# A change to a kernel

A Trainium2 kernel in raw Bass. Each change is traced through the code before it is run; then its result is given, and at the end why.

## The inputs

From the reference program:

~~~python
kernel_name = 'mk_recurrent_d1_jaxref_r4_863e00'
~~~

The reference program's inputs, by name, type and shape:

~~~text
L0_attn_src: float32 [4, 2048, 256]
L0_attn_Wq: float32 [256, 1024]
L0_attn_bq: float32 [1024]
L0_attn_Wk: float32 [256, 1024]
L0_attn_bk: float32 [1024]
L0_attn_Wv: float32 [256, 1024]
L0_attn_bv: float32 [1024]
L0_attn_Wo: float32 [1024, 256]
L0_attn_bo: float32 [256]
L0_attn_W1: float32 [256, 1024]
L0_attn_b1: float32 [1024]
L0_attn_W2: float32 [1024, 256]
L0_attn_b2: float32 [256]
L0_attn_g1: float32 [256]
L0_attn_be1: float32 [256]
L0_attn_g2: float32 [256]
L0_attn_be2: float32 [256]
L0_ffn_w_gate: float32 [704, 256]
L0_ffn_w_up: float32 [704, 256]
L0_ffn_w_down: float32 [256, 704]
~~~

## The kernel

This version passes the check below. Parts that the changes do not touch are left out, as marked.

~~~python
import numpy as np
import concourse.bass as bass
from concourse import mybir
from contextlib import ExitStack
F32 = mybir.dt.float32
F32R = mybir.dt.float32r
ALU = mybir.AluOpType
ACT = mybir.ActivationFunctionType
AX = mybir.AxisListType
NT = 64
NG = NT // 4
D = 256
# ... lines 13 to 19 left out
HALF = 352
# ... lines 21 to 23 left out
GU_ORDER = (((0, 1), "GU"), ((0, 0), "GU"), ((1, 0), "GU"), ((1, 1), "GU"), ((2, 1), "GU"), ((2, 0), "GU"), ((3, 0), "GU"), ((3, 1), "GU"))
GQ_LIST = [k for k, bank in GU_ORDER if bank == "QH"]
GU_LIST = [k for k, bank in GU_ORDER if bank == "GU"]
HU_ORDER = [k for k, _ in GU_ORDER]
SIGNALS = (
# ... lines 29 to 33 left out
    "xqT", "q", "guG", "guQ", "hT", "dw", "dn", "zs", "at", "f", "h", "x1T",
    "qr", "qe", "th", "hqc", "xqc", "xqTh", "hTh", "zc", "zh", "gth", "x1Th", "ge", "geh", "xn", "lnan", "lnbn",
    "sel", "Q", "hu", "hh", "hmx", "hsc", "hrd", "xmx", "xsc", "xrd", "xqTl", "hTl", "zi", "zd", "zq", "zl", "gb",
# ... lines 37 to 43 left out
    def wait_ge(self, sem, n):
        if n > self.seen.get(sem.name, 0):
            self.seen[sem.name] = n
            self.e.wait_ge(sem, n)
# ... lines 48 to 57 left out
def gate_up_rows(c):
    rows = []
    for t in range(*CHUNKS[c]):
        at = t * 128
        while at < t * 128 + 128:
# ... lines 63 to 65 left out
            last = rows[-1] if rows else None
            if n == 128 and last and last[3] == 128 and last[4] == s % 2 and last[5] + 128 * last[1] == row:
                rows[-1] = (last[0], last[1] + 1) + last[2:]
            else:
                rows.append((t, 1, at % 128, n, s % 2, row))
            at += n
    return rows
def build(nc, src, Wq, bq, Wk, bk, Wv, bv, Wo, bo, W1, b1, W2, b2, g1, be1, g2, be2,
# ... lines 74 to 79 left out
    ks_dram = nc.dram_tensor("ks_scratch", [NB, 128, 256], F32, kind="Internal").ap()
    ctx = ExitStack()
    with ctx:
        S = {n: ctx.enter_context(nc.semaphore("s_" + n)) for n in SIGNALS}
        def pb(name, cols):
            return ctx.enter_context(nc.psum_tensor(name, [128, cols], F32))
        QH, AC, GU = pb("QH", 1024), pb("AC", 1024), pb("GU", 1024)
        TT, DN = pb("TT", 512), pb("DN", 512)
        def sb(name, shape, dt=F32, scope=ctx):
            return scope.enter_context(nc.sbuf_tensor(name, shape, dt))
        sb("before_weights", [128, 24])
        wqh, wql = sb("wqh", [128, 2, 1024], F32R), sb("wql", [128, 2, 1024], F32R)
        w1h, w1l = sb("w1h", [128, 2, 1024], F32R), sb("w1l", [128, 2, 1024], F32R)
        w2h, w2l = sb("w2h", [128, 8, D], F32R), sb("w2l", [128, 8, D], F32R)
        wgh, wgl = sb("wgh", [128, 2, 1408], F32R), sb("wgl", [128, 2, 1408], F32R)
        wdh, wdl = sb("wdh", [128, 6, D], F32R), sb("wdl", [128, 5, D], F32R)
        sb("after_weights", [128, 8])
        V = ExitStack()
        am_w, sn_w, rs_w = ([sb(f"{n}{i}", [128, 88], F32, V) for i in range(3)] for n in ("am_w", "sn_w", "rs_w"))
        V.close()
        vec = {n: sb("v_" + n, [128, D]) for n in ("bo", "g1", "be1", "b2", "g2", "be2")}
        cols = sb("cols", [128, 12])
        g1c, be1c, b1c = cols[:, 0:2], cols[:, 2:4], cols[:, 4:12]
        ident = sb("ident", [128, 128])
        neg1 = sb("neg1", [128, 1])
        nhalf, eps4, neg4 = (sb(n, [128, 4]) for n in ("nhalf", "eps4", "neg4"))
        rstd, nmr = sb("rstd", [128, NT]), sb("nmr", [128, NT])
        C = ExitStack()
        rawc, vrows = sb("rawc", [128, 1408], F32, C), sb("vrows", [12, 128], F32, C)
        C.close()
        Xb0, XN = sb("xb0", [128, 4, D]), sb("XN", [128, 4, D])
        am_x, sn_x, rs_x = ([sb(f"{n}{i}", [128, 32]) for i in range(2)] for n in ("am_x", "sn_x", "rs_x"))
        A1 = ExitStack()
        raw = sb("raw", [128, 2816], F32, A1)
        wkh, wkl = sb("wkh", [128, 2, 1024], F32R, A1), sb("wkl", [128, 2, 1024], F32R, A1)
        Ex = sb("ex", [128, 1024], F32, A1)
        K_alt = sb("kah", [128, 1024], F32R, A1), sb("kal", [128, 1024], F32R, A1)
        X = [sb(f"xa{i}", [128, 4, D], F32, A1) for i in range(3)]
        U = [sb(f"u{i}", [128, 1024], F32, A1) for i in range(2)]
        Kh, Kl = sb("kh", [128, 1024], F32R, A1), sb("kl", [128, 1024], F32R, A1)
        xth = [sb(f"xth{i}", [128, 2, D], F32R, A1) for i in range(2)]
        xtl = [sb(f"xtl{i}", [128, 2, D], F32R, A1) for i in range(2)]
        xnh = [sb(f"xnh{i}", [128, D], F32R, A1) for i in range(2)]
        xnl = [sb(f"xnl{i}", [128, D], F32R, A1) for i in range(2)]
        mv = sb("mv", [128, NT, 2], F32, A1)
        bst = sb("bst", [128, 4, 6], F32, A1)
        vtm, nmA = sb("vtm", [128, 4], F32, A1), sb("nmA", [128, 4], F32, A1)
        A1.close()
        xnTh, xnTl = sb("xnTh", [128, 2, 512], F32R), sb("xnTl", [128, 2, 512], F32R)
        xa = sb("xa", [128, 512])
        dn_s, zhi = sb("dn_s", [128, 128]), sb("zhi", [128, 128], F32R)
        zd = sb("zd", [128, 512], F32R)
        sel, sel16, sg = sb("sel", [128, 8, 128], F32R), sb("sel16", [128, 16]), sb("sg", [128, 2])
        am_h = [sb(f"am_h{i}", [128, 44]) for i in range(2)]
        sn_h, rs_h = ([sb(f"{n}{i}", [128, 44]) for i in range(2)] for n in ("sn_h", "rs_h"))
        XC = sb("xc", [128, 512])
        HC = sb("hc", [128, 704])
        xqh, xql = sb("xqh", [128, 2, D], F32R), sb("xql", [128, 2, D], F32R)
        Q32 = sb("Q32", [128, 8, 512])
        EG = [sb(f"eg{i}", [128, 512]) for i in range(2)]
        HB = [sb(f"hb{i}", [128, 768]) for i in range(3)]
        bs, mvb = ({k: sb(n + k, [128, 4, w]) for k in ("lna", "lnb")} for n, w in (("bs", 6), ("mvb", 2)))
        vt, rsb = ({k: sb(n + k, [128, 4]) for k in ("lna", "lnb")} for n in ("vt", "rsb"))
        nm, nmb = sb("nm", [128, 4]), sb("nmb", [128, 4])
        ksB = sb("ksB", [128, 256])
        Mh, Ml = sb("Mh", [128, 8, D], F32R), sb("Ml", [128, 8, D], F32R)
        Xb = [Xb0, sb("xb1", [128, 4, D])]
        sb("main_rest", [128, 682])
        A2 = ExitStack()
        wv_s, wo_s = sb("wv_s", [128, 2, 1024], F32, A2), sb("wo_s", [128, 8, D], F32, A2)
        gt = sb("gt", [128, 2, 1024], F32, A2)
        wk_row, wv_row = gt[:, 0, :], gt[:, 1, :]
        wq_row = wk_row
        rawd = raw[:, 0:1408]
        ksum = sb("ksum", [128, 8], F32, A2)
        ksA = sb("ksA", [128, 256], F32, A2)
        kvt = sb("kvt", [128, 8, 128], F32, A2)
        mhl = [[sb(f"m{p}{i}", [128, 2 * D], F32R, A2) for p in "hl"] for i in range(4)]
        A2.close()
        x1 = [sb(f"x1{i}", [128, 4, D]) for i in range(2)]
        xTh, xTl = sb("xTh", [128, 2, 512], F32R), sb("xTl", [128, 2, 512], F32R)
        Gb = sb("Gb", [128, 4, D])
        RH = [sb(f"rh{i}", [128, 512], F32R) for i in range(4)]
        RL = [sb(f"rl{i}", [128, 512], F32R) for i in range(4)]
        hqh, hql = sb("hqh", [128, 6, 128], F32R), sb("hql", [128, 6, 128], F32R)
        rw3 = raw[:].rearrange("p (t k) -> p t k", k=D)
        rd3 = rawd.rearrange("p (t k) -> p t k", t=2)
        raw2 = raw[:, 0:2048]
        def k_buf(i):
            return (K_alt[0][:], K_alt[1][:]) if i % 2 else (Kh[:], Kl[:])
        def weight_turn(n):
            if n < 6:
                c, kt = n // 2, n % 2
                t0, t1 = CHUNKS[c]
                src_l = [rw3[:, t, kt * 128:(kt + 1) * 128] for t in range(t0, t1)]
                return src_l, 128, wgh[:, kt, t0 * 128:t1 * 128], wgl[:, kt, t0 * 128:t1 * 128]
            kt = n - 6
            return [rd3[:, t, min(kt * 128, 576):min(kt * 128, 576) + 128] for t in range(2)], 128, wdh[:, kt, :], wdl[:, kt, :] if kt < 5 else None
        def quant_w(k):
            if k == 3:
                return rawd, rawc[:], 88
            t0, t1 = CHUNKS[k]
            nb = (t1 - t0) * 16
            return raw[:, t0 * D:t1 * D], rawc[:, 0:nb * 16], nb
        def m_buf(b, r):
            return mhl[r][0][:], mhl[r][1][:]
        def kv_bank(b, hf):
            return AC[:, 0:512] if b == NB - 1 and hf else DN[:]
        def m_bank(b, r):
            return (DN[:], AC[:, 512:1024], AC[:, 0:512], DN[:])[r] if b == NB - 1 else DN[:]
        def blocks(v):
            return v.rearrange("p (n k) -> p n k", k=16)
        def spread(v, nb):
            return v.unsqueeze(2).broadcast_to([128, nb, 16])
        turn_at = {13: 0, 15: 1, 17: 2, 18: 3, 29: 4, 32: 5, 33: 6, 43: 7, 45: 8, 46: 9, 47: 10, 49: 11}
        quant_at = {9: 0, 11: 1, 18: 2, 27: 3}
        scale_at = {10: 0, 11: 1, 18: 2, 27: 3}
        c_at = {12: 0, 14: 1, 20: 2, 30: 3}
        up_at = {12: 0, 14: 1, 21: 2, 30: 3}
        down_at = {12: 0, 15: 1, 22: 2, 31: 3}
        in_at = {10: 0, 12: 1, 19: 2, 27: 3}
        out_at = {12: 0, 16: 1, 23: 2, 31: 3}
        rest_at = {3: 1, 6: 2, 8: 3}
        kv_at, m_at = {3: 0, 5: 1}, {6: 0, 7: 1, 9: 2, 10: 3}
        load_at = {0: 1, 4: 2, 6: 3}
        split_at = {3: 1, 6: 2, 7: 3}
        W_LATER = {1: (Wq, wqh, wql, 2), 2: (W1, w1h, w1l, 2), 3: (W2, w2h, w2l, 8)}
        WSL = (4, 6, 8, 10)
        WSH = (4, 6, 8, 9)
        def mst_done(k):
            b, r = k // 4, k % 4
            return S[f"m{r % 2}"], 32 * (2 * b + r // 2 + 1)
        def main_done(w):
            w.wait_ge(S["A_G"], 2 * NT)
# ... lines 214 to 243 left out
        def gu_bank(i, hf):
            return QH if (i % 4, hf) in GQ_LIST else GU
        def gu_done(i, hf):
            g, key = i // 4, (i % 4, hf)
            if key in GQ_LIST:
                return S["guQ"], len(GQ_LIST) * g + GQ_LIST.index(key) + 1
            return S["guG"], len(GU_LIST) * g + GU_LIST.index(key) + 1
        def gu_first(g, n):
            return [len(v) * g + max([k + 1 for k, (t, _) in enumerate(v) if t < n] + [0]) for v in (GU_LIST, GQ_LIST)]
        def hh_done(i, hf):
            return 8 * (i // 4) + HU_ORDER.index((i % 4, hf)) + 1
        block = ctx.enter_context(nc.Block())
        @block.sync
        def _(e):
# ... lines 258 to 310 left out
            for i in range(NT + 2):
# ... lines 312 to 349 left out
                if i == 8:
                    w.wait_ge(S["A_wsh"], WSH[3])
                    w.wait_ge(S["A_wsl"], WSL[3])
                    for c in range(3):
                        for t, nt, p, n, up, r in gate_up_rows(c):
                            rows = (wg, wu)[up][r:r + n * nt, :].rearrange("(t p) k -> p t k", p=n)
                            e.dma_start(rw3[p:p + n, t:t + nt, :], rows).then_inc(S[f"wgr{c}"], 16)
# ... lines 357 to 409 left out
        def _(e):
            w = Waits(e)
            def turn_x(pr):
# ... lines 413 to 418 left out
                for kt in range(2):
                    for t in range(2):
                        last = e.transpose(TT[:, kt * 256 + t * 128:kt * 256 + (t + 1) * 128],
                                           X[g % 3][:, t0 + t, kt * 128:(kt + 1) * 128], ident[:])
                last.then_inc(S["A_xT"], 1)
            def k_half(i, half):
# ... lines 425 to 432 left out
                for kt in range(2):
                    last = mm3(e, QH[:, c:c + 512], h[:, kt, o:o + 128], l[:, kt, o:o + 128],
                               wkh[:, kt, c:c + 512], wkl[:, kt, c:c + 512], kt == 0, kt == 1)
                last.then_inc(S["A_k"], 1)
            def g_half(i, half):
# ... lines 438 to 447 left out
                for kt, bank in ((0, AC), (1, GU)):
                    last = mm3(e, bank[:, c:c + 512], xnh[i % 2][:, kt * 128:(kt + 1) * 128],
                               xnl[i % 2][:, kt * 128:(kt + 1) * 128], kh[:, c:c + 512], kl[:, c:c + 512],
                               first, last_t)
                last.then_inc(S["A_G"], 1)
            def turn_cols():
                w.wait_ge(S["vec"], 48)
                w.wait_ge(S["cp"], 2)
                e.transpose(DN[:, 0:12], vrows[:], ident[0:12, 0:12]).then_inc(S["A_vT"], 1)
            def be1_w1():
                w.wait_ge(S["wraw"], 16)
                w.wait_ge(S["A_vc"], 1)
                for j in range(8):
                    for kt in range(2):
                        last = e.matmul(DN[:, j:j + 1], raw2[:, kt * 1024 + j * 128:kt * 1024 + (j + 1) * 128], be1c[:, kt:kt + 1],
                                        start=kt == 0, stop=kt == 1)
                last.then_inc(S["A_b1w"], 1)
            def turn_w(n):
                tiles, rows, _, _ = weight_turn(n)
# ... lines 467 to 471 left out
                for i, t in enumerate(tiles):
                    last = e.transpose(DN[0:rows, i * 128:(i + 1) * 128], t, ident[:])
                    if n == 11:
                        last = e.transpose(DN[0:64, i * 128:(i + 1) * 128], t[:, 64:128], ident[:])
                last.then_inc(S["A_wT"], 1)
            def kv_map(b, hf):
# ... lines 478 to 487 left out
                for j in range(4 * hf, 4 * hf + 4):
                    for kt in range(2):
                        for p in (0, 64):
                            ch = slice(j * 128 + p, j * 128 + p + 64)
                            o = (j % 4) * 128 + p
                            last = e.matmul(bank[p:p + 64, o:o + 64], wv_s[:, kt, ch], gt[:, kt, ch], start=kt == 0, stop=kt == 1,
                                            skip_group_check=True, tile_position=(0, p))
                last.then_inc(S["A_kv"], 1)
            def m_map(b, r):
                w.wait_ge(S["A_kvc"], 4 * b + 4)
                w.wait_ge(S["wv"], 96)
                if r and b < NB - 1:
                    w.wait_ge(S["A_ml"], 4 * b + r)
                if r == 3 and b == NB - 1:
                    w.wait_ge(S["A_ml"], 4 * b + 1)
                bank = m_bank(b, r)
                for j in (2 * r, 2 * r + 1):
                    last = e.matmul(bank[:, (j % 2) * D:(j % 2 + 1) * D], kvt[:, j, :], wo_s[:, j, :], start=True, stop=True)
                last.then_inc(S["A_M"], 1)
            def extra_pe(i):
                b, r = i // TB - 1, i % TB
                if i == 2:
                    turn_cols()
                if i == 5:
                    be1_w1()
                if i in turn_at:
                    turn_w(turn_at[i])
                if b >= 0 and r in kv_at:
                    kv_map(b, kv_at[r])
                if b >= 0 and r in m_at:
                    m_map(b, m_at[r])
            def turn_xq(g, pr):
                w.wait_ge(S["A_xTh"], NT // 2)
                w.wait_ge(S["A_xTl"], NT // 2)
                w.wait_ge(S["xout"], 2 * g + pr + 1)
                w.wait_ge(S["hTh"], 2 * (4 * g - 1 if pr == 0 else 4 * g))
                w.wait_ge(S["hTl"], 2 * (4 * g - 1 if pr == 0 else 4 * g))
                x = xa[:].rearrange("p (t d) -> p t d", t=2)
                for kt in range(2):
                    for t in range(2):
                        last = e.transpose(turn_dst(TT, kt, t), turn_src(x, 0, kt, t), ident[:])
                last.then_inc(S["xqT"], 1)
            def proj(j, wh, wl, xh, xl):
                for kt in range(2):
                    last = mm3(e, QH[:, (j % 2) * 512:(j % 2 + 1) * 512], wh[:, kt, j * 128:(j + 1) * 128],
                               wl[:, kt, j * 128:(j + 1) * 128], xh[:, kt, :], xl[:, kt, :], kt == 0, kt == 1)
                return last
            def q_proj(g, j):
                w.wait_ge(S["A_K"], 2 * NT)
                w.wait_ge(S["xtl"], 64 * (g + 1))
                w.wait_ge(S["A_wsh"], WSH[1])
                w.wait_ge(S["A_wsl"], WSL[1])
                if j >= 2:
                    w.wait_ge(S["Q"], 8 * g + j - 1)
                else:
                    w.wait_ge(S["geh"], 8 * (g - 1) + 7 + j)
                    w.wait_ge(S["gel"], 8 * (g - 1) + 7 + j)
                proj(j, wqh, wql, xnTh, xnTl).then_inc(S["q"], 1)
            def den_sums(g):
                w.wait_ge(S["A_ml"], 4 * NB)
                w.wait_ge(S["Q"], 8 * g + 8)
                w.wait_ge(S["mld"], 48 * (g // 4 + 1))
                w.wait_ge(S["gb"], 4 * (g - 1) + DN_TILE + 1)
                for j in range(8):
                    for t in range(4):
                        last = e.matmul(DN[t * 32:(t + 1) * 32, 256:384], ksB[:, j * 32:(j + 1) * 32], Q32[:, j, t * 128:(t + 1) * 128],
                                        start=j == 0, stop=j == 7, skip_group_check=True, tile_position=(0, t * 32))
                last.then_inc(S["dn"], 1)
            def z_spread(g, j):
                w.wait_ge(S["zd"], 4 * g + 4)
                w.wait_ge(S["sel"], 6)
                if j >= 2:
                    w.wait_ge(S["zh"], 8 * g + j - 1)
                    w.wait_ge(S["zl"], 8 * g + j - 1)
                elif GQ_LIST:
                    w.wait_ge(S["hh"], hh_done(4 * g + GQ_LIST[-1][0], GQ_LIST[-1][1]))
                else:
                    w.wait_ge(S["Q"], 8 * g + 8)
                e.matmul(QH[:, (j % 2) * 512:(j % 2 + 1) * 512], sel[:, j, :], zd[:], start=True, stop=True).then_inc(S["zs"], 1)
            def acc(j, wh, wl, tiles=range(4)):
                for t in tiles:
                    last = mm3(e, AC[:, t * D:(t + 1) * D], RH[j % 4][:, t * 128:(t + 1) * 128],
                               RL[j % 4][:, t * 128:(t + 1) * 128], wh[:, j, :], wl[:, j, :],
                               j == 0 and t % 2 == 0, j == 7, True)
                return last
            def at_step(g, j):
                w.wait_ge(S["A_gt0"], NB)
                w.wait_ge(S["A_ml"], 4 * NB)
                n = j + 1 if j < 6 else 8
                w.wait_ge(S["zh"], 8 * g + n)
                w.wait_ge(S["zl"], 8 * g + n)
                w.wait_ge(S["mld"], 48 * (g // 4 + 1))
                if g:
                    w.wait_ge(S["lnb"], 10 * (g - 1) + 2)
                if j < 6:
                    last = acc(j, Mh, Ml)
                else:
                    tiles = (0, 1) if j == 6 else (2, 3)
                    acc(6, Mh, Ml, tiles)
                    last = acc(7, Mh, Ml, tiles)
                last.then_inc(S["at"], 1)
            def f_step(g, j):
                w.wait_ge(S["geh"], 8 * g + j + 1)
                w.wait_ge(S["gel"], 8 * g + j + 1)
                w.wait_ge(S["A_wsh"], WSH[3])
                w.wait_ge(S["A_wsl"], WSL[3])
                w.wait_ge(S["lnan"], 4 * g + 4)
                if g < NG - 1 or j < 6:
                    last = acc(j, w2h, w2l)
                else:
                    w.wait_ge(S["geh"], 8 * g + 8)
                    w.wait_ge(S["gel"], 8 * g + 8)
                    tiles = (0, 1) if j == 6 else (2, 3)
                    acc(6, w2h, w2l, tiles)
                    last = acc(7, w2h, w2l, tiles)
                last.then_inc(S["f"], 1)
            def turn_x1(g, pr):
                o = QH[:, pr * 512:(pr + 1) * 512]
                w.wait_ge(S["lnan"], 4 * g + 2 * pr + 2)
                w.wait_ge(S["zh"], 8 * g + 7 + pr)
                w.wait_ge(S["zl"], 8 * g + 7 + pr)
                for kt in range(2):
                    for t in range(2):
                        last = e.transpose(turn_dst(o, kt, t), turn_src(x1[g % 2], pr, kt, t), ident[:])
                last.then_inc(S["x1T"], 1)
            def h_proj(g, j):
                w.wait_ge(S["x1Th"], 2 * g + 2)
                w.wait_ge(S["x1Tl"], 2 * g + 2)
                w.wait_ge(S["A_wsh"], WSH[2])
                w.wait_ge(S["A_wsl"], WSL[2])
                if j >= 2:
                    w.wait_ge(S["geh"], 8 * g + j - 1)
                    w.wait_ge(S["gel"], 8 * g + j - 1)
                proj(j, w1h, w1l, xTh, xTl).then_inc(S["h"], 1)
            def gate_up(i, hf):
                g, t = i // 4, i % 4
                o, bank = (t % 2) * 128, gu_bank(i, hf)
                w.wait_ge(S["A_gt1"], NB)
                w.wait_ge(S["xqTh"], 2 * g + t // 2 + 1)
                w.wait_ge(S["xqTl"], 2 * g + t // 2 + 1)
                w.wait_ge(S["A_wTh"], 6)
                w.wait_ge(S["A_wTl"], 6)
                v = GQ_LIST if bank is QH else GU_LIST
                k = v.index((t, hf))
                if bank is QH and k == 0:
                    w.wait_ge(S["Q"], 8 * g + 8)
                else:
                    tile, half = v[k - 1]
                    w.wait_ge(S["hh"], hh_done(4 * (g if k else g - 1) + tile, half) if g or k else 0)
                for part in range(2):
                    c = hf * 704 + part * HALF
                    for kt in range(2):
                        last = mm3(e, bank[:, part * 512:part * 512 + HALF], xqh[:, kt, o:o + 128], xql[:, kt, o:o + 128],
                                   wgh[:, kt, c:c + HALF], wgl[:, kt, c:c + HALF], kt == 0, kt == 1)
                last.then_inc(gu_done(i, hf)[0], 1)
            def turn_h(i, hf):
# ... lines 644 to 650 left out
                for n, k in enumerate(H_BLOCKS[hf]):
                    last = e.transpose(TT[:, n * 128:(n + 1) * 128], HB[i % 3][:, k * 128:(k + 1) * 128], ident[:])
                last.then_inc(S["hT"], 1)
            def down(i):
# ... lines 655 to 662 left out
                for k in range(5):
                    mm3(e, DN[:, 0:D], hqh[:, k, :], hql[:, k, :], wdh[:, k, :], wdl[:, k, :], k == 0, False)
                e.matmul(DN[:, 0:D], hqh[:, 5, :], wdh[:, 5, :], start=False, stop=False)
                last = e.matmul(DN[:, 0:D], hql[:, 5, :], wdh[:, 5, :], start=False, stop=True)
                last.then_inc(S["dw"], 1)
            w.wait_ge(S["A_st"], 8)
            w.wait_ge(S["cp"], 2)
            for _ in range(10):
                e.transpose(DN[:, 0:128], ident[:], ident[:])
            turn_x(0)
            for _ in range(18):
                e.transpose(DN[:, 0:128], ident[:], ident[:])
            k_half(0, 0)
            k_half(0, 1)
            turn_x(1)
            k_half(1, 0)
            k_half(1, 1)
            for g in range(NG):
                a, b, c, d = 4 * g, 4 * g + 1, 4 * g + 2, 4 * g + 3
                if g:
                    g_half(d - 4, 0)
                    g_half(d - 4, 1)
                    extra_pe(d - 4 + 2)
                k_half(c, 0)
                k_half(c, 1)
                g_half(a, 0)
                g_half(a, 1)
                extra_pe(a + 2)
                k_half(d, 0)
                k_half(d, 1)
                if g + 1 < NG:
                    turn_x(2 * g + 2)
                g_half(b, 0)
                g_half(b, 1)
                extra_pe(b + 2)
                g_half(c, 0)
                g_half(c, 1)
                extra_pe(c + 2)
                if g + 1 < NG:
                    k_half(a + 4, 0)
                    k_half(a + 4, 1)
                    turn_x(2 * g + 3)
                    k_half(b + 4, 0)
                    k_half(b + 4, 1)
            g_half(NT - 1, 0)
            g_half(NT - 1, 1)
            extra_pe(NT + 1)
            q_proj(0, 0)
            q_proj(0, 1)
            kv_map(NB - 1, 0)
            q_proj(0, 2)
            kv_map(NB - 1, 1)
            q_proj(0, 3)
            m_map(NB - 1, 0)
            m_map(NB - 1, 1)
            turn_xq(0, 0)
            q_proj(0, 4)
            q_proj(0, 5)
            m_map(NB - 1, 2)
            gate_up(0, 1)
            m_map(NB - 1, 3)
            q_proj(0, 6)
            q_proj(0, 7)
            gate_up(0, 0)
            den_sums(0)
            gate_up(1, 0)
            z_spread(0, 0)
            z_spread(0, 1)
            gate_up(1, 1)
            at_step(0, 0)
            z_spread(0, 2)
            z_spread(0, 3)
            turn_xq(0, 1)
            at_step(0, 1)
            gate_up(2, 1)
            z_spread(0, 4)
            z_spread(0, 5)
            at_step(0, 2)
            at_step(0, 3)
            z_spread(0, 6)
            turn_h(0, 0)
            z_spread(0, 7)
            at_step(0, 4)
            turn_h(0, 1)
            at_step(0, 5)
            at_step(0, 6)
            at_step(0, 7)
            gate_up(2, 0)
            down(0)
            turn_x1(0, 0)
            turn_x1(0, 1)
            gate_up(3, 0)
            h_proj(0, 0)
            h_proj(0, 1)
            gate_up(3, 1)
            turn_h(1, 0)
            h_proj(0, 2)
            h_proj(0, 3)
            f_step(0, 0)
            f_step(0, 1)
            h_proj(0, 4)
            h_proj(0, 5)
            turn_h(1, 1)
            f_step(0, 2)
            h_proj(0, 6)
            down(1)
            f_step(0, 3)
            h_proj(0, 7)
            q_proj(1, 0)
            f_step(0, 4)
            turn_h(2, 0)
            q_proj(1, 1)
            f_step(0, 5)
            q_proj(1, 2)
            turn_h(2, 1)
            q_proj(1, 3)
            f_step(0, 6)
            f_step(0, 7)
            turn_xq(1, 0)
            q_proj(1, 4)
            q_proj(1, 5)
            gate_up(4, 1)
            q_proj(1, 6)
            q_proj(1, 7)
            gate_up(4, 0)
            turn_h(3, 0)
            den_sums(1)
            gate_up(5, 0)
            down(2)
            z_spread(1, 0)
            z_spread(1, 1)
            gate_up(5, 1)
            turn_h(3, 1)
            at_step(1, 0)
            z_spread(1, 2)
            z_spread(1, 3)
            turn_xq(1, 1)
            down(3)
            at_step(1, 1)
            gate_up(6, 1)
            z_spread(1, 4)
            z_spread(1, 5)
            at_step(1, 2)
            at_step(1, 3)
            z_spread(1, 6)
            turn_h(4, 0)
            z_spread(1, 7)
            at_step(1, 4)
            turn_h(4, 1)
            at_step(1, 5)
            at_step(1, 6)
            at_step(1, 7)
            gate_up(6, 0)
            down(4)
            turn_x1(1, 0)
            turn_x1(1, 1)
            gate_up(7, 0)
            h_proj(1, 0)
            h_proj(1, 1)
            gate_up(7, 1)
            turn_h(5, 0)
            h_proj(1, 2)
            h_proj(1, 3)
            f_step(1, 0)
            f_step(1, 1)
            h_proj(1, 4)
            h_proj(1, 5)
            turn_h(5, 1)
            f_step(1, 2)
            h_proj(1, 6)
            down(5)
            for g in range(1, NG - 1):
                a, b, c, d = 4 * g, 4 * g + 1, 4 * g + 2, 4 * g + 3
                f_step(g, 3)
                h_proj(g, 7)
                q_proj(g + 1, 0)
                f_step(g, 4)
                turn_h(c, 0)
                q_proj(g + 1, 1)
                f_step(g, 5)
                q_proj(g + 1, 2)
                turn_h(c, 1)
                q_proj(g + 1, 3)
                f_step(g, 6)
                f_step(g, 7)
                turn_xq(g + 1, 0)
                q_proj(g + 1, 4)
                q_proj(g + 1, 5)
                gate_up(a + 4, 1)
                q_proj(g + 1, 6)
                q_proj(g + 1, 7)
                gate_up(a + 4, 0)
                turn_h(d, 0)
                den_sums(g + 1)
                gate_up(b + 4, 0)
                down(c)
                z_spread(g + 1, 0)
                z_spread(g + 1, 1)
                gate_up(b + 4, 1)
                turn_h(d, 1)
                at_step(g + 1, 0)
                z_spread(g + 1, 2)
                z_spread(g + 1, 3)
                turn_xq(g + 1, 1)
                down(d)
                at_step(g + 1, 1)
                gate_up(c + 4, 1)
                z_spread(g + 1, 4)
                z_spread(g + 1, 5)
                at_step(g + 1, 2)
                at_step(g + 1, 3)
                z_spread(g + 1, 6)
                turn_h(a + 4, 0)
                z_spread(g + 1, 7)
                at_step(g + 1, 4)
                turn_h(a + 4, 1)
                at_step(g + 1, 5)
                at_step(g + 1, 6)
                at_step(g + 1, 7)
                gate_up(c + 4, 0)
                down(a + 4)
                turn_x1(g + 1, 0)
                turn_x1(g + 1, 1)
                gate_up(d + 4, 0)
                h_proj(g + 1, 0)
                h_proj(g + 1, 1)
                gate_up(d + 4, 1)
                turn_h(b + 4, 0)
                h_proj(g + 1, 2)
                h_proj(g + 1, 3)
                f_step(g + 1, 0)
                f_step(g + 1, 1)
                h_proj(g + 1, 4)
                h_proj(g + 1, 5)
                turn_h(b + 4, 1)
                f_step(g + 1, 2)
                h_proj(g + 1, 6)
                down(b + 4)
            f_step(NG - 1, 3)
            turn_h(NT - 2, 0)
            f_step(NG - 1, 4)
            turn_h(NT - 2, 1)
            h_proj(NG - 1, 7)
            turn_h(NT - 1, 0)
            down(NT - 2)
            f_step(NG - 1, 5)
            turn_h(NT - 1, 1)
            f_step(NG - 1, 6)
            down(NT - 1)
            f_step(NG - 1, 7)
        @block.scalar
        def _(e):
            w = Waits(e)
            def split_w(n, m0=0, m1=8):
                _, hi, _, t = W_LATER[n]
                src_w = raw2.rearrange("p (t n) -> p t n", t=t)
                if n == 1:
                    w.wait_ge(S["A_wq"], m0 + 1)
                    w.wait_ge(S["wqr"], 80)
                else:
                    w.wait_ge(S["wraw"], 16 * (n - 1))
                if n == 2:
                    w.wait_ge(S["A_vc"], 1)
                    for kt in range(2):
                        e.activation(hi[:, kt, :], src_w[:, kt, :], ACT.Identity, scale=g1c[:, kt:kt + 1]).then_inc(S["A_wsh"], 1)
                else:
                    e.activation(hi[:, m0:m1, :], src_w[:, m0:m1, :], ACT.Copy).then_inc(S["A_wsh"], 1)
            def ln_apply(i):
                g = i // 4
                x = X[g % 3][:, i % 4, 0:D - 1]
                w.wait_ge(S["A_rs"], g + 1)
                w.wait_ge(S["A_nm"], g + 1)
                w.wait_ge(S["A_st"], 8 * g + 8)
                e.activation(x, x, ACT.Identity, bias=nmr[:, i:i + 1], scale=rstd[:, i:i + 1]).then_inc(S["A_xn"], 1)
            def wk_hi(half):
                c, rt = half * 512, raw2.rearrange("p (t n) -> p t n", t=2)
                w.wait_ge(S[f"A_wk{half}"], 2)
                w.wait_ge(S["bk"], 16)
                w.wait_ge(S["cp"], 2)
                e.activation(wkh[:, 0, c:c + 512], rt[:, 0, c:c + 512], ACT.Copy).then_inc(S["A_wsh"], 1)
                e.activation(wkh[:, 1, c:c + 512], rt[:, 1, c:c + 512], ACT.Identity, bias=ident[:, 127:128]).then_inc(S["A_wsh"], 1)
# ... lines 944 to 955 left out
            def k_exp(i, half):
# ... lines 957 to 960 left out
                e.activation(Ex[:, c:c + 512], QH[:, c:c + 512], ACT.Exp, bias=neg1[:, 0:1]).then_inc(S["A_e"], 1)
# ... lines 962 to 967 left out
            def wT_hi(n):
                tiles, rows, hi, _ = weight_turn(n)
                w.wait_ge(S["A_wT"], n + 1)
                e.activation(hi, DN[0:rows, 0:len(tiles) * 128], ACT.Copy).then_inc(S["A_wTh"], 1)
# ... lines 972 to 1004 left out
            def q_bank(j):
                return QH[:, (j % 2) * 512:(j % 2 + 1) * 512]
# ... lines 1007 to 1014 left out
            def z_hi(g, j):
# ... lines 1016 to 1020 left out
                ring_hi(j, q_bank(j), "zh")
# ... lines 1022 to 1075 left out
            def x1_hi(g, pr):
                w.wait_ge(S["x1T"], 2 * g + pr + 1)
                e.activation(xTh[:, :, pr * 256:(pr + 1) * 256], pair(QH[:, pr * 512:(pr + 1) * 512]), ACT.Copy).then_inc(S["x1Th"], 1)
            def z_sign(g):
                w.wait_ge(S["zi"], 2 * g + 2)
                w.wait_ge(S["sel"], 6)
                w.wait_ge(S["zd"], 4 * g)
# ... lines 1083 to 1370 left out
        def _(e):
# ... lines 1372 to 1413 left out
            def k_elu(i, half):
# ... lines 1415 to 1420 left out
                e.scalar_tensor_tensor(U[i % 2][:, c:c + 512], Ex[:, c:c + 512], 1.0, QH[:, c:c + 512],
# ... lines 1422 to 1458 left out
            def wT_lo(n):
                tiles, rows, hi, lo = weight_turn(n)
# ... lines 1461 to 1464 left out
                else:
                    e.tensor_tensor(lo, DN[0:rows, 0:len(tiles) * 128], f(hi), ALU.subtract).then_inc(S["A_wTl"], 1)
# ... lines 1467 to 1495 left out
            def q_elu(g, j):
                bank, r = QH[:, (j % 2) * 512:(j % 2 + 1) * 512], EG[j % 2]
# ... lines 1498 to 1506 left out
            def gate_mul(i, hf):
                g, n = i // 4, hh_done(i, hf)
# ... lines 1509 to 1513 left out
                e.tensor_tensor(hb, hb, bank[:, 512:512 + HALF], ALU.mult).then_inc(S["hh"], 1)
# ... lines 1515 to 1524 left out
            def h_max(i):
                w.wait_ge(S["hh"], max(hh_done(i, 0), hh_done(i, 1)))
# ... lines 1527 to 1562 left out
            def xT_half(g, pr, done, hi_done, sem):
# ... lines 1564 to 1566 left out
                e.tensor_tensor(l, pair(QH[:, pr * 512:(pr + 1) * 512]), f(h), ALU.subtract).then_inc(S[sem], 1)
# ... lines 1568 to 1593 left out
            def last_sum(pr):
                g, v, b, m = NG - 1, 10 * (NG - 1) + 5 * pr, bs["lnb"], mvb["lnb"]
                tiles = slice(2 * pr, 2 * pr + 2)
# ... lines 1597 to 1627 left out
            def den_inverse(g):
                w.wait_ge(S["dn"], g + 1)
                w.wait_ge(S["zc"], g)
                w.wait_ge(S["zd"], 4 * g)
# ... lines 1632 to 1634 left out
            def z_parts(g):
                w.wait_ge(S["zi"], 2 * g + 2)
                w.wait_ge(S["zc"], g + 1)
                w.wait_ge(S["sel"], 6)
                w.wait_ge(S["zs"], 8 * g)
                for t in range(4):
                    r = slice(32 * t, 32 * t + 32)
                    e.scalar_tensor_tensor(zd[r, t * 128:(t + 1) * 128], dn_s[r, :], sg[r, 0:1], f(zhi[r, :]),
                                           ALU.mult, ALU.add).then_inc(S["zd"], 1)
            def z_mul(g, j):
                bank = QH[:, (j % 2) * 512:(j % 2 + 1) * 512]
                w.wait_ge(S["zs"], 8 * g + j + 1)
                w.wait_ge(S["dn"], g + 1)
                e.tensor_tensor(bank, Q32[:, j, :], bank, ALU.mult).then_inc(S["zq"], 1)
            def z_lo(g, j):
                w.wait_ge(S["zq"], 8 * g + j + 1)
                w.wait_ge(S["zh"], 8 * g + j + 1)
# ... lines 1652 to 1655 left out
                e.tensor_tensor(RL[j % 4][:], QH[:, (j % 2) * 512:(j % 2 + 1) * 512], f(RH[j % 4][:]), ALU.subtract).then_inc(S["zl"], 1)
            def gelu_lo(g, j):
# ... lines 1658 to 1660 left out
                e.tensor_tensor(RL[j % 4][:], QH[:, (j % 2) * 512:(j % 2 + 1) * 512], f(RH[j % 4][:]), ALU.subtract).then_inc(S["gel"], 1)
            e.memset(neg1[:], -1.0).then_inc(S["cv"], 1)
            e.memset(ksA[:], 0.0).then_inc(S["cv"], 1)
            def wk_less(half):
# ... lines 1665 to 1668 left out
                for t, rows in ((0, 128), (1, 127)):
                    e.tensor_tensor(rt[0:rows, t, c:c + 512], rt[0:rows, t, c:c + 512], wk_row[0:rows, c:c + 512],
                                    ALU.subtract).then_inc(S[f"A_wk{half}"], 1)
            def wq_less(t):
                rows = 127 if t else 128
                wq_raw = raw2[0:rows, t * 1024:(t + 1) * 1024]
                w.wait_ge(S["wqr"], 80)
                e.tensor_tensor(wq_raw, wq_raw, wq_row[0:rows, :], ALU.subtract).then_inc(S["A_wq"], 1)
            def wk_lo(half):
# ... lines 1678 to 1684 left out
                e.scalar_tensor_tensor(wkl[:, 1, c:c + 512], rt[:, 1, c:c + 512], ident[:, 127:128], f(wkh[:, 1, c:c + 512]),
# ... lines 1686 to 1730 left out
                    split_w(rest_at[i], m, 2 * m, 2 * m)
            ln_pair(0, 0)
            ln_pair(0, 1)
            ln_aggr(0)
            ones_col(0)
            w.wait_ge(S["A_nm"], 1)
            wk_less(0)
            wk_less(1)
            wk_lo(0)
            xT_lo(0)
            wk_lo(1)
            for g in range(NG):
                a, b, c, d = 4 * g, 4 * g + 1, 4 * g + 2, 4 * g + 3
                if g:
                    extra_dve(c - 4)
                    k_elu(c - 4, 0)
                if g:
                    k_lo(b - 4)
                    k_elu(c - 4, 1)
                    late_dve(c - 4)
                if g:
                    xT_lo(2 * g)
                    extra_dve(d - 4)
                    k_elu(d - 4, 0)
                    k_elu(d - 4, 1)
                    k_lo(c - 4)
                    late_dve(d - 4)
                extra_dve(a)
                k_elu(a, 0)
                k_elu(a, 1)
                if 0 < g < NG - 1:
                    ln_pair(g + 1, 0)
                if g:
                    k_lo(d - 4)
                    late_dve(a)
                if 0 < g < NG - 1:
                    ln_pair(g + 1, 1)
                xT_lo(2 * g + 1)
                extra_dve(b)
                k_elu(b, 0)
                if not g:
                    ln_pair(1, 0)
                k_elu(b, 1)
                k_lo(a)
                if not g:
                    ln_pair(1, 1)
                if g + 1 < NG:
                    ln_aggr(g + 1)
                    ones_col(g + 1)
                late_dve(b)
            extra_dve(NT - 2)
            k_elu(NT - 2, 0)
            k_lo(NT - 3)
            k_elu(NT - 2, 1)
            late_dve(NT - 2)
            extra_dve(NT - 1)
            k_elu(NT - 1, 0)
            k_elu(NT - 1, 1)
            k_lo(NT - 2)
            late_dve(NT - 1)
            k_lo(NT - 1)
            late_dve(NT)
            extra_dve(NT)
            extra_dve(NT + 1)
            extra_dve(NT + 2)
            main_done(w)
            w.wait_ge(S["cp"], 2)
            e.memset(f(zd[:]), 0.0).then_inc(S["sel"], 1)
            e.tensor_reduce(sel16[:], ident[:].rearrange("p (k m) -> p m k", k=8), AX.X, ALU.add).then_inc(S["sel"], 1)
            e.tensor_reduce(sg[:], ident[:].rearrange("p (k s m) -> p s k m", k=4, s=2), AX.XY, ALU.add).then_inc(S["sel"], 1)
            w.wait_ge(S["sel"], 3)
            e.tensor_copy(sel[:].rearrange("p j (s n) -> p (j s) n", s=2), sel16[:].unsqueeze(2).broadcast_to([128, 16, 64])).then_inc(S["sel"], 1)
            e.tensor_copy(sg[:, 0:1], sg[:, 1:2]).then_inc(S["sel"], 1)
            w.wait_ge(S["sel"], 5)
            e.tensor_scalar(sg[:, 1:2], sg[:, 0:1], -2.0, 1.0, ALU.mult, ALU.add).then_inc(S["sel"], 1)
            q_elu(0, 0)
            x_round(0, 0)
            kv_out(NB - 1, 0)
            q_elu(0, 1)
            kv_out(NB - 1, 1)
            q_elu(0, 2)
            q_elu(0, 3)
            m_lo(NB - 1, 0)
            xq_lo(0, 0)
            m_lo(NB - 1, 1)
            m_lo(NB - 1, 2)
            q_elu(0, 4)
            q_elu(0, 5)
            gate_mul(0, 1)
            k_sums(NB - 1)
            m_lo(NB - 1, 3)
            x_round(0, 1)
            q_elu(0, 6)
            q_elu(0, 7)
            gate_mul(0, 0)
            h_max(0)
            den_inverse(0)
            z_parts(0)
            gate_mul(1, 0)
            z_mul(0, 0)
            z_mul(0, 1)
            maps_done(w)
            z_lo(0, 0)
            h_scale(0)
            z_lo(0, 1)
            gate_mul(1, 1)
            z_mul(0, 2)
            z_mul(0, 3)
            xq_lo(0, 1)
            h_max(1)
            z_lo(0, 2)
            z_lo(0, 3)
            h_round(0)
            z_mul(0, 4)
            z_mul(0, 5)
            z_lo(0, 4)
            z_lo(0, 5)
            z_mul(0, 6)
            z_mul(0, 7)
            h_lo(0, 0)
            z_lo(0, 6)
            z_lo(0, 7)
            gate_mul(2, 1)
            h_scale(1)
            h_lo(0, 1)
            ln1_add(0, 0)
            ln1_stats(0, 0)
            ln1_add(0, 1)
            ln1_stats(0, 1)
            ln1_norm(0, 0)
            ln1_norm(0, 1)
            gate_mul(2, 0)
            xT_half(0, 0, "x1T", "x1Th", "x1Tl")
            xT_half(0, 1, "x1T", "x1Th", "x1Tl")
# ... lines 1865 to 2070 left out
        def _(e):
            w = Waits(e)
            def rstd_of(g):
# ... lines 2074 to 2076 left out
                cols = slice(4 * g, 4 * g + 4)
# ... lines 2078 to 2130 left out
            def ln1_rstd(g, pr):
                tiles = slice(2 * pr, 2 * pr + 2)
# ... lines 2133 to 2150 left out
            def last_rstd(pr):
                tiles = slice(2 * pr, 2 * pr + 2)
# ... lines 2153 to 2194 left out
            e.memset(ident[:], 0.0).then_inc(S["cp"], 1)
            w.wait_ge(S["cp"], 1)
            e.affine_select(out=ident[:], in_=ident[:], compare_op=ALU.not_equal, fill=1.0, base=0,
# ... lines 2198 to 2201 left out
            def wv_less(t):
                rows = 127 if t else 128
                w.wait_ge(S["wv"], 96)
                e.tensor_tensor(wv_s[0:rows, t, :], wv_s[0:rows, t, :], wv_row[0:rows, :], ALU.subtract).then_inc(S["A_wv"], 1)
# ... lines 2206 to 2310 left out
def kernel(**inputs):
# ... lines 2312 to 2317 left out
    for name in ["L0_attn_" + n for n in _INS] + ["L0_ffn_" + n for n in _FFN]:
        a = _np.ascontiguousarray(inputs[name])
        arrays[f"in_{name}"] = a
        args.append(nc.dram_tensor(f"in_{name}", a.shape, _mybir.dt.from_np(a.dtype), kind="ExternalInput").ap())
# ... lines 2322 to 2325 left out
~~~

## The check

Each version is built for the chip and then run in the instruction-level simulator with its race detector on. The run must end, and the outputs must be finite and agree with the reference within bounds. A version can fail by a data race, a semaphore race, a deadlock, NaN or inf, wrong values, a read of memory that it has not written, or a refusal by the build. The simulator fills memory that was never written with NaN and refuses most reads of bytes that still belong to an earlier tile. The race detector takes semaphore waits and drains, with what follows from them, as order. Queue order serves between TensorE's matmuls and transposes, except in the row-tile case below; on another engine it does not order a compute instruction's write after an earlier compute instruction's read, whatever the distance. It also counts as data races, when nothing orders them, two engines on one PSUM bank and 32-partition quadrant, reads included; two matmuls from different row tiles of one tiling mode into one bank and quadrant; and two Pool instructions in which different Q7 cores both read or both write the same 16 partitions, the cores being counted from each operand's start partition. A wait on an engine's compute instruction covers its earlier compute instructions. Most reads of SBUF or PSUM bytes last written under another tensor's name are refused, padding included.

## Change 1, to the kernel above

~~~diff
--- before.py
+++ after.py
@@ -553,17 +553,21 @@
                         last = e.matmul(DN[t * 32:(t + 1) * 32, 256:384], ksB[:, j * 32:(j + 1) * 32], Q32[:, j, t * 128:(t + 1) * 128],
                                         start=j == 0, stop=j == 7, skip_group_check=True, tile_position=(0, t * 32))
                 last.then_inc(S["dn"], 1)
-            def z_spread(g, j):
+            def z_pair(g, j):
                 w.wait_ge(S["zd"], 4 * g + 4)
                 w.wait_ge(S["sel"], 6)
-                if j >= 2:
-                    w.wait_ge(S["zh"], 8 * g + j - 1)
-                    w.wait_ge(S["zl"], 8 * g + j - 1)
-                elif GQ_LIST:
-                    w.wait_ge(S["hh"], hh_done(4 * g + GQ_LIST[-1][0], GQ_LIST[-1][1]))
+                if j:
+                    w.wait_ge(S["zh"], 8 * g + j)
+                    w.wait_ge(S["zl"], 8 * g + j)
                 else:
                     w.wait_ge(S["Q"], 8 * g + 8)
-                e.matmul(QH[:, (j % 2) * 512:(j % 2 + 1) * 512], sel[:, j, :], zd[:], start=True, stop=True).then_inc(S["zs"], 1)
+                last = []
+                for k, p in ((0, 0), (1, 1), (0, 1), (1, 0)):
+                    rows, c = slice(64 * p, 64 * p + 64), 256 * p
+                    last.append(e.matmul(QH[:, k * 512 + c:k * 512 + c + 256], sel[rows, j + k, :], zd[rows, c:c + 256],
+                                         start=True, stop=True, tile_position=(64 * p, 0)))
+                last[2].then_inc(S["zs"], 1)
+                last[3].then_inc(S["zs"], 1)
             def acc(j, wh, wl, tiles=range(4)):
                 for t in tiles:
                     last = mm3(e, AC[:, t * D:(t + 1) * D], RH[j % 4][:, t * 128:(t + 1) * 128],
@@ -726,22 +730,18 @@
             gate_up(0, 0)
             den_sums(0)
             gate_up(1, 0)
-            z_spread(0, 0)
-            z_spread(0, 1)
+            z_pair(0, 0)
             gate_up(1, 1)
             at_step(0, 0)
-            z_spread(0, 2)
-            z_spread(0, 3)
+            z_pair(0, 2)
             turn_xq(0, 1)
             at_step(0, 1)
             gate_up(2, 1)
-            z_spread(0, 4)
-            z_spread(0, 5)
+            z_pair(0, 4)
             at_step(0, 2)
             at_step(0, 3)
-            z_spread(0, 6)
             turn_h(0, 0)
-            z_spread(0, 7)
+            z_pair(0, 6)
             at_step(0, 4)
             turn_h(0, 1)
             at_step(0, 5)
@@ -789,24 +789,20 @@
             den_sums(1)
             gate_up(5, 0)
             down(2)
-            z_spread(1, 0)
-            z_spread(1, 1)
+            z_pair(1, 0)
             gate_up(5, 1)
             turn_h(3, 1)
             at_step(1, 0)
-            z_spread(1, 2)
-            z_spread(1, 3)
+            z_pair(1, 2)
             turn_xq(1, 1)
             down(3)
             at_step(1, 1)
             gate_up(6, 1)
-            z_spread(1, 4)
-            z_spread(1, 5)
+            z_pair(1, 4)
             at_step(1, 2)
             at_step(1, 3)
-            z_spread(1, 6)
             turn_h(4, 0)
-            z_spread(1, 7)
+            z_pair(1, 6)
             at_step(1, 4)
             turn_h(4, 1)
             at_step(1, 5)
@@ -856,24 +852,20 @@
                 den_sums(g + 1)
                 gate_up(b + 4, 0)
                 down(c)
-                z_spread(g + 1, 0)
-                z_spread(g + 1, 1)
+                z_pair(g + 1, 0)
                 gate_up(b + 4, 1)
                 turn_h(d, 1)
                 at_step(g + 1, 0)
-                z_spread(g + 1, 2)
-                z_spread(g + 1, 3)
+                z_pair(g + 1, 2)
                 turn_xq(g + 1, 1)
                 down(d)
                 at_step(g + 1, 1)
                 gate_up(c + 4, 1)
-                z_spread(g + 1, 4)
-                z_spread(g + 1, 5)
+                z_pair(g + 1, 4)
                 at_step(g + 1, 2)
                 at_step(g + 1, 3)
-                z_spread(g + 1, 6)
                 turn_h(a + 4, 0)
-                z_spread(g + 1, 7)
+                z_pair(g + 1, 6)
                 at_step(g + 1, 4)
                 turn_h(a + 4, 1)
                 at_step(g + 1, 5)
~~~

### Trace

1. Hunks in order.
 - Hunk 1 replaces `z_spread(g, j)` with `z_pair(g, j)`. Waits on `zd` and `sel` stay. The `zh`/`zl` thresholds become `8 * g + j`, and `Q` is kept for j = 0. One full matmul per j becomes four half-K matmuls into both halves of `QH`, with `tile_position=(64 * p, 0)`. `zs` is incremented by the third and fourth.
 - Hunk 2 (group 0 calls) pairs 0/1, 2/3 and 4/5 in place; spreads 6 and 7 become `z_pair(0, 6)` after `turn_h(0, 0)`.
 - Hunk 3 (group 1) does the same, around `turn_h(4, 0)`.
 - Hunk 4 (loop for g + 1) does the same, around `turn_h(a + 4, 0)`.

2. The four matmuls, run by hand for g = 0, j = 0. The loop is `for k, p in ((0, 0), (1, 1), (0, 1), (1, 0))`, with `rows = 64p..64p+63` and `c = 256 * p`.
 - M1 (0,0): `sel[0:64, 0, :]`, `zd[0:64, 0:256]`, output `QH[:, 0:256]`, row tile 0.
 - M2 (1,1): `sel[64:128, 1, :]`, `zd[64:128, 256:512]`, output `QH[:, 768:1024]`, row tile 64.
 - M3 (0,1): `sel[64:128, 0, :]`, `zd[64:128, 256:512]`, output `QH[:, 256:512]`, row tile 64.
 - M4 (1,0): `sel[0:64, 1, :]`, `zd[0:64, 0:256]`, output `QH[:, 512:768]`, row tile 0.
 `QH` has 1024 fp32 columns, hence two 2 KiB banks: M1 and M3 write bank 0, M2 and M4 write bank 1. Each output spans 128 partitions, so all four quadrants. A middle trip (j = 4) differs only in the `sel` index, and so does the last (j = 6, using `sel` 6 and 7).

3. Does halving K keep the values? `z_parts` writes `zd[r, t*128:(t+1)*128]` only for `r = slice(32*t, 32*t+32)`, and the rest is zero from `e.memset(f(zd[:]), 0.0)`. Columns 0:256 (t = 0, 1) are nonzero only in rows 0..63; columns 256:512 only in rows 64..127. The dropped half of the contraction is zero, so the sums are the same. Both column halves of both banks are written, which leaves no stale columns.

4. Accumulation bits. Every matmul has `start=True, stop=True`. M3's start clears the written-bits of bank 0, M1's columns included, but the Trainium skill's PSUM page says that only bits are cleared and the data stay. Nothing later adds onto M1's columns, so no value is lost here.

5. Operand legality. K is 64 with start partition 0 or 64, matching the row positions 0 and 64; the output starts at partition 0, matching column position 0. M is 128 and N is 256, within a bank. Stationary and moving operands are both F32R and start in the same partition. No refusal is visible.

6. Are the bank reuses still guarded? For j = 0, `w.wait_ge(S["Q"], 8 * g + 8)` covers the evacuation of all eight query projections. For j = 2, `zh` and `zl` ≥ 8g + 2 mean that tiles 0 and 1 have been read by both ring-part engines. At j = 6 the value is 8g + 6, tiles 4 and 5. Both banks are free of earlier readers, because the threshold covers the later tile of the previous pair. The removed `GQ_LIST` branch was dead: no entry of `GU_ORDER` has "QH".

7. Deadlock through the moved spread 6? In group 0 `z_pair(0, 6)` needs `zl` of 6, produced by `z_lo(0, 5)`. On the Vector queue that precedes `z_mul(0, 6)` and follows `h_round(0)`. `turn_h(0, 0)` has its waits left out; the printed Vector order puts `h_round(0)` ahead of every instruction that needs spread 6, and `h_lo(0, 0)` behind `z_mul(0, 7)`, which already depended on a spread after `turn_h(0, 0)`. No cycle shows. `z_pair(0, 2)` needs `z_lo(0, 1)`, while `z_mul(0, 2)` comes after that on Vector, so that is free as well. The queue orders for groups past 0 on the other engines are left out.

8. Counts of `zs`. Each pair gives two increments, four pairs give 8 per group, as before. `z_mul(g, j)` waits for `8 * g + j + 1`: for j = 0 that is one increment, intended to be M3's, and for j = 1 two. `z_parts` waits for `8 * g`, all of the previous group. The arithmetic agrees.

9. Are M1 and M3 ordered? They share bank 0 and all four quadrants, from row tile 0 and row tile 64 of the same 64-row tiling. No wait stands between M1 and M3: all waits are at the head of `z_pair`, before the loop. Queue order between TensorE instructions does not serve across row tiles of one tiling mode that write one bank and quadrant. Could order be chained through M2? M2 to M3 is one row tile; but no wait or drain stands between M1 and M2 or between M2 and M3, so M2 adds nothing. Through M4? It comes after M3 in the queue and gives nothing either. M1 and M3 therefore stay unordered.

10. The same for bank 1: M2 (row tile 64) and M4 (row tile 0). M1 to M4 is ordered within row tile 0, but M2 to M4 has no chain. The interleaving (0,0), (1,1), (0,1), (1,0) makes neighbours in the queue hit different banks, and likely keeps the streams apart in time. The Trainium skill's PSUM page, however, reports that different row tiles writing one bank × quadrant raise a collision, and that software has to synchronise them. Staggering the issue is not a synchronisation; disjoint columns do not help either, because the conflict is per bank and quadrant.

11. A second question is the `zs` pair: M3 in row tile 64 and M4 in row tile 0 both increment one semaphore, and `z_mul(g, j)` reads bank 0 on the first. The TensorE page says that matmuls complete in program order, which would keep M3's increment first. This is weaker than step 9 and comes later, since M1 and M3 conflict before either increment matters.

12. Weighing. Values, counts, bank reuse and operand rules hold on the printed lines. The fault is in the first `z_pair(0, 0)`: M1 against M3 in bank 0, then M2 against M4 in bank 1, two row tiles of one mode with no semaphore between them. It recurs in every pair of every group and depends on no timing for a detector that asks for order. The forecast is a data race in PSUM, ahead of any semaphore complaint about `zs`; the remaining doubt is whether the staggered order is accepted as a sequence.

Verdict before the run: it fails with a data race (chance of passing: 14 in 100).

### Result

The version failed with a data race.

~~~text
PsumBankConflict: PSUM bank conflict (core 0): PE WRITE(QH) and the earlier PE WRITE(QH) both use PSUM bank 0, partitions 0-31, and nothing orders them: the earlier instruction is PE instruction #2026 and engine PE is only synchronized with PE instructions through #2013. PSUM collision: two Tensor Engine matmuls from different row tiles (stationary operands at SBUF partitions 0 and 64, tiling mode 64x128) write the same PSUM bank quadrant (partitions 0-127 and 0-127) without ordering. The PE array runs different row tiles of one tiling mode concurrently; on trn2 this is NRT error 1004 (PSUM_COLLISION) at 4 or more fp32 columns per matmul and silently wrong sums at 1-2 columns.
Prior Instruction I-3293 :  PE Matmult wait:S[s_sel]>=6 out=[dt.float32@QH_set:[[1024, 128], [1, 256]]] in=[dt.float32r@zd_set:[[512, 64], [1, 256]], dt.float32r@sel_set:[[1024, 64], [1, 128]]] start_tensor_calc=True stop_tensor_calc=True tile_size=(64, 128) tile_position=(0, 0) 
Current Instruction I-3295 :  PE Matmult out=[dt.float32@QH_set+256:[[1024, 128], [1, 256]]] in=[dt.float32r@zd_set+33024:[[512, 64], [1, 256]], dt.float32r@sel_set+65536:[[1024, 64], [1, 128]]] start_tensor_calc=True stop_tensor_calc=True tile_size=(64, 128) tile_position=(64, 0)  update:S[s_zs]++1
~~~

## Trying a fix

Step 9 found this: I-3293 (PE #2026, position (0, 0)) is M1 and I-3295 (position (64, 0), `QH_set+256`) is M3, both in bank 0, with PE synchronized only through #2013. Step 10's M2 and M4 need the same wait between the two halves.

~~~diff
--- before.py
+++ after.py
@@ -32,5 +32,5 @@
     "A_ks", "A_gt1", "A_kvc", "A_ml",
     "cp", "A_rs", "A_nm", "A_vt", "A_Kl0", "A_xl", "A_wv", "A_qi", "A_qp",
-    "xqT", "q", "guG", "guQ", "hT", "dw", "dn", "zs", "at", "f", "h", "x1T",
+    "xqT", "q", "guG", "guQ", "hT", "dw", "dn", "zs", "zhalf", "at", "f", "h", "x1T",
     "qr", "qe", "th", "hqc", "xqc", "xqTh", "hTh", "zc", "zh", "gth", "x1Th", "ge", "geh", "xn", "lnan", "lnbn",
     "sel", "Q", "hu", "hh", "hmx", "hsc", "hrd", "xmx", "xsc", "xrd", "xqTl", "hTl", "zi", "zd", "zq", "zl", "gb",
@@ -564,4 +564,8 @@
                 last = []
                 for k, p in ((0, 0), (1, 1), (0, 1), (1, 0)):
+                    if len(last) == 2:
+                        for m in last:
+                            m.then_inc(S["zhalf"], 1)
+                        w.wait_ge(S["zhalf"], 8 * g + j + 2)
                     rows, c = slice(64 * p, 64 * p + 64), 256 * p
                     last.append(e.matmul(QH[:, k * 512 + c:k * 512 + c + 256], sel[rows, j + k, :], zd[rows, c:c + 256],
@@ -1636,5 +1640,5 @@
             def z_mul(g, j):
                 bank = QH[:, (j % 2) * 512:(j % 2 + 1) * 512]
-                w.wait_ge(S["zs"], 8 * g + j + 1)
+                w.wait_ge(S["zs"], 8 * g + j // 2 * 2 + 2)
                 w.wait_ge(S["dn"], g + 1)
                 e.tensor_tensor(bank, Q32[:, j, :], bank, ALU.mult).then_inc(S["zq"], 1)
~~~

M1 and M2 add two to `zhalf`; the wait for `8 * g + j + 2` counts both before M3 and M4, closing both banks. `z_mul` now counts both `zs` increments, so their order across row tiles cannot matter. One more semaphore is needed. The remaining risk is the moved spread 6: from group 1 on, the Vector order is left out, and a `z_mul` of 6 ahead of the rounding for `turn_h` would deadlock. Chance of passing: 72 in 100.

The patched version passed the check.

The run confirms the order within each pair, and the moved spread 6 made no deadlock; the patched version was not run on a chip. The patch cures the fault and keeps `z_pair`. It gives up overlap between the first two matmuls and the last two. The `z_mul` hunk makes an even j wait for both `zs` increments, an order that no run shows to be needed.

## Why change 1 failed

The deciding rule is in the check's text and on the Trainium skill's PSUM page: queue order does not serve across row tiles of one tiling mode that write one bank and quadrant, and disjoint columns do not excuse it. Before the change, `z_spread` issued one matmul over all 128 partitions per bank, so no second row tile existed there.

The hazard is real on trn2: the page measured error 1004 at 4 or more columns. Whether this interleaving overlaps on a chip is not run.

The trace in hindsight. Steps 9 and 10 decided it, and the result settles step 12's doubt: the staggered order is not taken as a sequence. Step 10's "likely keeps the streams apart in time" was a guess that no run tests. Step 7 rested partly on left-out waits and queue orders; the patched version keeps the moved calls and ended without a deadlock, which bears it out. The failing run stopped at the bank 0 pair, so it showed nothing of bank 1. Step 11's question about the two `zs` increments was not put to a test: the failing run did not report it, and in the patched version `z_mul` waits for both.

To carry over. When a full-K matmul is split into row tiles, list the row tile and PSUM bank and quadrant of each piece, and look for a wait or a drain that orders, directly or through other instructions, any two pieces from different row tiles of one tiling mode that share a bank and quadrant; interleaving banks in issue order does not supply it.
